# A change to a kernel

A Trainium2 kernel in raw Bass. Each change is traced through the code before it is run; then its result is given, and at the end why.

## The inputs

From the reference program:

~~~python
kernel_name = 'mk_adj_preln_d2_adj_r2_984c3d'
~~~

The reference program's inputs, by name, type and shape:

~~~text
x: float32 [32, 256, 128]
adj: float32 [256, 256]
L0_gnn_W1: float32 [256, 128]
L0_gnn_b1: float32 [256]
L0_gnn_g1: float32 [256]
L0_gnn_be1: float32 [256]
L0_gnn_W2: float32 [128, 256]
L0_gnn_b2: float32 [128]
L0_gnn_g2: float32 [128]
L0_gnn_be2: float32 [128]
L1_gnn_Wg0: float32 [128, 128]
L1_gnn_bg0: float32 [128]
L1_gnn_Wg1: float32 [128, 128]
L1_gnn_bg1: float32 [128]
L1_gnn_Wih: float32 [4, 512, 128]
L1_gnn_Whh: float32 [4, 512, 128]
L1_gnn_bih: float32 [4, 512]
L1_gnn_bhh: float32 [4, 512]
~~~

## The kernel

This version passes the check below. Parts that the changes do not touch are left out, as marked.

~~~python
import concourse.bass as bass
from concourse import mybir
from contextlib import ExitStack
F32 = mybir.dt.float32
F32R = mybir.dt.float32r
ALU = mybir.AluOpType
ACT = mybir.ActivationFunctionType
AX = mybir.AxisListType
P = 128
KIB = 1024
def gnn_lstm_kernel(nc, x, adj, W1, b1, g1, be1, W2, b2, g2, be2,
                    Wg0, bg0, Wg1, bg1, Wih, Whh, bih, bhh, out):
    B, N, D = x.shape
    TT = N // P
    HH = W1.shape[0] // P
    GB = 4
    NG = B // GB
    GC = GB * N
    BANK = 512
    CHUNKS = NG // 2
    CB = 2 * GB
    SKIP = Wih.shape[0]
    GATES = Wih.shape[1] // P
    RG = TT * GB
    EPS = 1e-5
    R_B1, R_G1, R_BE1 = 0, HH, 2 * HH
    R_B2, R_G2, R_BE2 = 3 * HH, 3 * HH + 1, 3 * HH + 2
    R_BIH = 3 * HH + 3
    R_BHH = R_BIH + SKIP * GATES
    ROWS = R_BHH + SKIP * GATES
    ctx = ExitStack()
    with ctx:
        base = -(-nc.sbuf_base // 64) * 64
        def row_bytes(shape):
            n = 4
            for d in shape[1:]:
                n *= d
            return n
        def at(name, shape, dt, offset):
            return nc.alloc_sbuf_tensor_at(name, shape, dt, offset=base + offset)
        NMAT = 2 * SKIP - 1
        HALF = NG // 2
# ... lines 43 to 45 left out
        z1 = at("z1", [P, HH, NG, GC], F32, AT_Z)
        h_hi = at("h_hi", [P, NG, GC], F32R, AT_Z)
        h_lo = at("h_lo", [P, NG, GC], F32R, AT_Z + 32 * KIB)
        z2 = at("z2", [P, NG, GC], F32, AT_Z2)
        agg_hi = at("agg_hi", [P, 2, GC], F32R, AT_Z2)
# ... lines 51 to 67 left out
        cell = at("cell", [P, HALF, BANK], F32, AT_Z2 + 16 * KIB)
        h_sum = at("h_sum", [P, 2, GC], F32, AT_Z2 + 24 * KIB)
        wl_hi = at("wl_hi", [P, NMAT, GATES, P], F32R, AT_WL)
        wl_lo = at("wl_lo", [P, NMAT, GATES, P], F32R, AT_WL + NMAT * 2 * KIB)
# ... lines 72 to 83 left out
        raw_1 = at("raw_1", [P, HH, D], F32, AT_Z + 52 * KIB)
        ahat_t = at("ahat_t", [P, TT, N], F32, AT_Z + 54 * KIB)
        lnst1 = at("lnst1", [P, CHUNKS, 2 * RG, 6], F32, AT_Z + 60 * KIB)
        lnt1 = at("lnt1", [P, CHUNKS, 6, 2 * RG], F32, AT_Z + 62 * KIB)
        raw_l = at("raw_l", [P, NMAT, GATES, D], F32, AT_R)
        small = {"at": AT_SMALL}
        def sb(name, shape, dt=F32):
            t = at(name, shape, dt, small["at"])
            small["at"] += -(-row_bytes(shape) // 32) * 32
            return t
        ident = sb("ident", [P, P])
        ident_r = sb("ident_r", [P, P], F32R)
        adj_hi = sb("adj_hi", [P, TT, N], F32R)
        adj_lo = sb("adj_lo", [P, TT, N], F32R)
        wg_hi = sb("wg_hi", [P, 2, P], F32R)
        wg_lo = sb("wg_lo", [P, 2, P], F32R)
        bg_r = sb("bg_r", [P, 2, P], F32R)
        rs_rows = sb("rs_rows", [P, N], F32R)
        vec = sb("vec", [P, ROWS])
        lbias = sb("lbias", [P, SKIP * GATES])
        mv = sb("mv", [P, 3, 2])
        sc_a = sb("sc_a", [P, 3])
        sh_a = sb("sh_a", [P, 3])
        deg = sb("deg", [P, 5, TT])
        bnt = sb("bnt", [P, 4, HH])
        powers = sb("powers", [P, 2 * RG])
        lnst = sb("lnst", [P, 2, RG, 6])
        lnt = sb("lnt", [P, 2, 6, RG])
        rstd1 = sb("rstd1", [P, CHUNKS, 2 * RG])
        shift1 = sb("shift1", [P, CHUNKS, 2 * RG])
        rstd = sb("rstd", [P, 2, RG])
        shift = sb("shift", [P, 2, RG])
        ps = ctx.enter_context(nc.psum_tensor("ps", [P, 8, BANK], F32))
        def both(first):
            return ps[:, first:first + 2, :].rearrange("p a c -> p (a c)")
        def sem(name):
            return ctx.enter_context(nc.semaphore(name))
        ld_adj, ld_w1, ld_w, ld_vec, ld_bg, ld_lstm = (sem(n) for n in ("ld_adj", "ld_w1", "ld_w", "ld_vec", "ld_bg", "ld_lstm"))
        LOADS = [(0, GB), (GB, GB)] + [(c * CB, CB) for c in range(1, CHUNKS)]
        ld_x = [sem(f"ld_x{n}") for n in range(len(LOADS))]
        x_landed = sem("x_landed")
        const_ready = sem("const_ready")
        setup_ps = sem("setup_ps")
        setup_sb = sem("setup_sb")
        rs_ps = sem("rs_ps")
        rs_read = sem("rs_read")
        ident_ready = sem("ident_ready")
        wl_ps, wl_head, wl_done = sem("wl_ps"), sem("wl_head"), sem("wl_done")
        step = sem("step")
        pstep = sem("pstep")
        var_ready, root_ready = sem("var_ready"), sem("root_ready")
        st_ready, stat_ready = sem("st_ready"), sem("stat_ready")
        n_act = sem("n_act")
        agg_ps, agg_head, agg_tail = (sem(n) for n in ("agg_ps", "agg_head", "agg_tail"))
        z1_ps, z1_sb = sem("z1_ps"), sem("z1_sb")
        bn1_ready, bn2_ready = sem("bn1_ready"), sem("bn2_ready")
        hid_ready, z2_ps, z2_sb = sem("hid_ready"), sem("z2_ps"), sem("z2_sb")
        y_ready, y_ps, x1_ready = sem("y_ready"), sem("y_ps"), sem("x1_ready")
        n_ready, n_head, n_tail = sem("n_ready"), sem("n_head"), sem("n_tail")
        agg2_ps, agg2_head, agg2_tail = (sem(n) for n in ("agg2_ps", "agg2_head", "agg2_tail"))
        r_ps, r_head, r_tail = sem("r_ps"), sem("r_head"), sem("r_tail")
        u_ps, u_head, u_tail = sem("u_ps"), sem("u_head"), sem("u_tail")
        h_ps, h_head, h_tail = sem("h_ps"), sem("h_head"), sem("h_tail")
        gates_ps = sem("gates_ps")
        ig_ready, f_ready, o_ready = sem("ig_ready"), sem("f_ready"), sem("o_ready")
        c_ready, tc_ready, h_done = sem("c_ready"), sem("tc_ready"), sem("h_done")
        sum_ready, last_sum_ready = sem("sum_ready"), sem("last_sum_ready")
        out_ps, row_ready = sem("out_ps"), sem("row_ready")
        out_done = sem("out_done")
        def act_tiles(g):
            return RG // 2 if g < 2 else RG // 4
        LN_ROWS = [(first // CB, slice(first % CB // GB * RG, (first % CB + graphs) // GB * RG)) for first, graphs in LOADS]
        STEPS = []
        for w in range(1, SKIP + 1):
            count = N // w
            parts = -(-count * GB // BANK)
            for s in range(w):
                for c in range(parts):
                    STEPS.append((w, s, c * (count // parts), count // parts))
        LAST = len(STEPS) - 1
        BEHIND = (0, 0, 0, 0)
        TURN = (0, 1, 2, 3)
        ROWS_AFTER, ROWS_APART = 5, 2
        ORDER, due, units = [], [], 0
        rounds = (NG // HALF) * len(STEPS)
        for r in range(rounds + max(BEHIND)):
            for q in TURN:
                if 0 <= r - BEHIND[q] < rounds:
                    turn, n = divmod(r - BEHIND[q], len(STEPS))
                    ORDER.append((turn * HALF + q, n))
                    units += 1
                    if due and due[0][1] <= units:
                        ORDER.append((due.pop(0)[0], None))
                        due = [(g, max(at_unit, units + ROWS_APART)) for g, at_unit in due]
                    if n == LAST:
                        due.append((turn * HALF + q, units + ROWS_AFTER))
                        due.sort()
        AT_END = [g for g, _ in due]
        ORDER += [(g, None) for g in AT_END]
        assert [g for g, n in ORDER if n is None] == list(range(NG))
        UNIT = {}
        for g, n in ORDER:
            if n is not None:
                UNIT[g, n] = len(UNIT)
        def row_banks(g):
            if g in AT_END:
                first = 2 * (AT_END.index(g) % 4)
                return first, first + 1
            return 1, 5
        LAST_G = NG - 1
        SUMS = 2
        def slot_done(g, n):
            if n:
                return UNIT[g, n - 1] + 1
            return UNIT[g - HALF, LAST] + 1 if g >= HALF else 0
        def seq(t, g, w, s, first, count):
            v = t[:, g, :].rearrange("p (t b) -> p t b", b=GB)
            lo = first * w + s
            return v[:, lo:lo + (count - 1) * w + 1:w, :]
        block = ctx.enter_context(nc.Block())
        @block.sync
        def _(sp):
            def load_x(n):
                first, graphs = LOADS[n]
                for t in range(TT):
                    sp.dma_start(x_row[:, t, first:first + graphs, :],
                                 x[first:first + graphs, t * P:(t + 1) * P, :].rearrange("b p d -> p b d")
                                 ).then_inc(ld_x[n], 16)
            sp.dma_start(raw_a[:, :, :], adj.rearrange("(t p) m -> p t m", p=P)).then_inc(ld_adj, 16)
            load_x(0)
            load_x(1)
            sp.dma_start(raw_1[:, :, :], W1.rearrange("(k p) d -> p k d", p=P)).then_inc(ld_w1, 16)
            for n in range(2, len(LOADS)):
                load_x(n)
            for n in range(len(LOADS)):
                sp.wait_ge(ld_x[n], 16 * TT)
                sp.sem_inc(x_landed, 1)
            sp.dma_start(raw_2[:, :], W2).then_inc(ld_w, 16)
            sp.dma_start(raw_g[:, 0, :], Wg0).then_inc(ld_w, 16)
            sp.dma_start(raw_g[:, 1, :], Wg1).then_inc(ld_w, 16)
            for w in range(SKIP):
                sp.dma_start(raw_l[:, w, :, :], Wih[w].rearrange("(q p) d -> p q d", p=P)).then_inc(ld_lstm, 16)
            for w in range(1, SKIP):
                sp.dma_start(raw_l[:, SKIP + w - 1, :, :], Whh[w].rearrange("(q p) d -> p q d", p=P)).then_inc(ld_lstm, 16)
            sp.wait_ge(const_ready, 5)
            for q in (0, 32, 64):
                for layer, v in ((0, bg0), (1, bg1)):
                    sp.dma_start(raw_bg[q:q + 1, layer, :], v.rearrange("(k p) -> k p", p=P)).then_inc(ld_bg, 16)
            with sp.Fori(0, NG) as g:
                for t in range(TT):
                    sp.wait_ge(row_ready, g * TT + (t + 1))
                    sp.dma_start(out[bass.ds(g * GB, GB), t * P:(t + 1) * P, :].rearrange("b p d -> p b d"),
                                 x_row[:, t, bass.ds(g * GB, GB), :]).then_inc(out_done, 16)
            sp.wait_ge(out_done, 16 * TT * NG)
        @block.gpsimd
        def _(pool):
            pool.memset(ident[:, :], 0.0).then_inc(const_ready, 1)
            pool.wait_ge(const_ready, 1)
            pool.affine_select(out=ident[:, :], in_=ident[:, :], compare_op=ALU.not_equal, fill=1.0,
                               base=0, pattern=[[-1, P]], channel_multiplier=1).then_inc(const_ready, 1)
            pool.memset(raw_bg[:, :, :], 0.0).then_inc(const_ready, 1)
            pool.memset(ones[:, :], 1.0).then_inc(const_ready, 1)
            pool.memset(rs_rows[:, :].bitcast(F32), 0.0).then_inc(const_ready, 1)
            pool.memset(powers[:, :], -0.5).then_inc(const_ready, 1)
            pool.wait_ge(const_ready, 6)
            links = {"value": 0}
            def link(instruction):
                links["value"] = links["value"] + 1
                instruction.then_inc(pstep, 1)
                pool.wait_ge(pstep, links["value"])
            def root(n, dst, v):
                pool.wait_ge(var_ready, n + 1)
                pool.tensor_tensor(dst, v, powers[:, 0:v.shape[-1]], ALU.pow).then_inc(root_ready, 1)
            def layernorm_stats(n, stats, temps, rstd_, shift_):
                even, odd = stats[:, :, 1], stats[:, :, 4]
                mean2, diff, both_, sq, v4, less_mean2 = temps
                half_r = both_
                pool.wait_ge(st_ready, n + 1)
                pool.tensor_tensor(mean2, even, odd, ALU.add)
                pool.tensor_tensor(diff, even, odd, ALU.subtract)
                link(pool.tensor_tensor(both_, stats[:, :, 2], stats[:, :, 5], ALU.add))
                pool.tensor_tensor(sq, diff, diff, ALU.mult)
                pool.tensor_scalar(less_mean2, mean2, -1.0, None, ALU.mult)
                link(pool.tensor_scalar(v4, both_, 4.0 / D, 4.0 * EPS, ALU.mult, ALU.add))
                link(pool.tensor_tensor(v4, v4, sq, ALU.add))
                link(pool.tensor_tensor(half_r, v4, powers[:, 0:v4.shape[-1]], ALU.pow))
                pool.tensor_tensor(shift_, less_mean2, half_r, ALU.mult)
                pool.tensor_scalar(rstd_, half_r, 2.0, None, ALU.mult).then_inc(stat_ready, 1)
                pool.wait_ge(stat_ready, n + 1)
            def normalise(dst, n, g, rstd_, shift_):
                k = g % 2
                if g >= 2:
                    pool.wait_ge(n_head, n - 1)
                    pool.wait_ge(n_tail, n - 1)
                for m in range(RG - act_tiles(g)):
                    t, b = divmod(m, GB)
                    last = pool.tensor_scalar(dst[:, k, t, b, :], x_row[:, t, g * GB + b, :],
                                              rstd_[:, m:m + 1], shift_[:, m:m + 1], ALU.mult, ALU.add)
                last.then_inc(n_ready, 1)
            root(0, deg[:, 4, :], deg[:, 3, :])
            for n, (first, graphs) in enumerate(LOADS):
                c, rows = LN_ROWS[n]
                layernorm_stats(n, lnst1[:, c, rows, :], [lnt1[:, c, t, rows] for t in range(6)],
                                rstd1[:, c, rows], shift1[:, c, rows])
                for g in range(first // GB, (first + graphs) // GB):
                    rows = slice(g % 2 * RG, (g % 2 + 1) * RG)
                    normalise(normed, g, g, rstd1[:, c, rows], shift1[:, c, rows])
            root(1, bnt[:, 1, 0:HH], bnt[:, 0, 0:HH])
            root(2, bnt[:, 1, 0:1], bnt[:, 0, 0:1])
            for g in range(NG):
                k = g % 2
                layernorm_stats(len(LOADS) + g, lnst[:, k, :, :], [lnt[:, k, t, :] for t in range(6)], rstd[:, k, :], shift[:, k, :])
                normalise(normed2, NG + g, g, rstd[:, k, :], shift[:, k, :])
            for g in range(LAST_G):
                pool.wait_ge(h_done, UNIT[g, LAST] + 1)
                if g >= SUMS:
                    pool.wait_ge(out_ps, g - SUMS + 1)
                pool.tensor_tensor(h_sum[:, g % SUMS, :], h_hi[:, g, :].bitcast(F32), h_lo[:, g, :].bitcast(F32),
                                   ALU.add).then_inc(sum_ready, 1)
        @block.tensor
        def _(pe):
            def three(dst, w_hi, w_lo, m_hi, m_lo, start, stop):
                pe.matmul(dst, w_hi, m_hi, start=start, stop=False, skip_group_check=True)
                pe.matmul(dst, w_hi, m_lo, start=False, stop=False, skip_group_check=True)
                return pe.matmul(dst, w_lo, m_hi, start=False, stop=stop, skip_group_check=True)
            def aggregate(k, a_hi, a_lo, done):
                for b in range(GB):
                    for m in range(TT):
                        rows = slice((m * GB + b) * D, (m * GB + b + 1) * D)
                        last = three(ps[:, 2 * k + b // 2, (b % 2) * N:(b % 2 + 1) * N], s_hi[:, k, rows], s_lo[:, k, rows],
                                     a_hi[:, m, :], a_lo[:, m, :], m == 0 and b % 2 == 0, m == TT - 1)
                last.then_inc(done, 1)
            pe.wait_ge(const_ready, 5)
            pe.wait_ge(ld_adj, 16)
            for m in range(TT):
                for n in range(TT):
                    last = pe.transpose(ps[:, 0, m * N + n * P:m * N + (n + 1) * P],
                                        raw_a[:, n, m * P:(m + 1) * P], ident[:, :])
            last.then_inc(setup_ps, 1)
            pe.wait_ge(ld_w1, 16)
            for k in range(HH):
                last = pe.transpose(ps[:, 1, k * P:(k + 1) * P], raw_1[:, k, :], ident[:, :])
            last.then_inc(setup_ps, 1)
            pe.wait_ge(setup_sb, 2)
            for m in range(TT):
                for n in range(TT):
                    last = pe.transpose(ps[:, 4, m * N + n * P:m * N + (n + 1) * P],
                                        a_norm[:, n, m * P:(m + 1) * P], ident[:, :])
            last.then_inc(setup_ps, 1)
            pe.wait_ge(setup_sb, 3)
            with pe.Fori(0, CHUNKS) as i:
                for k in range(2):
                    pe.wait_ge(n_tail, 2 * i + k + 1)
                    pe.wait_ge(agg_tail, 2 * i + k + 1)
                    aggregate(k, ahat_hi, ahat_lo, agg_ps)
                for k in range(2):
                    pe.wait_ge(agg_tail, 2 + 2 * i + k + 1)
                    for hh in range(HH):
                        pe.wait_ge(z1_sb, 2 * (2 * i + k) + hh + 1)
                        for c in range(2):
                            cols = slice(c * BANK, (c + 1) * BANK)
                            last = three(ps[:, 4 + 2 * hh + c, :], w1_hi[:, hh, :], w1_lo[:, hh, :],
                                         agg_hi[:, k, cols], agg_lo[:, k, cols], True, True)
                        last.then_inc(z1_ps, 1)
            pe.wait_ge(ld_vec, 16 * 8)
            pe.wait_ge(z1_sb, 2 + 2 * NG)
            pe.transpose(ps[:, 5, 0:ROWS], raw_v[:, :], ident[0:ROWS, 0:ROWS]).then_inc(setup_ps, 1)
            pe.wait_ge(ld_w, 48)
            for k in range(HH):
                last = pe.transpose(ps[:, 6, k * P:(k + 1) * P], raw_2[:, k * P:(k + 1) * P], ident[:, :])
            last.then_inc(setup_ps, 1)
            for m in range(TT):
                last = pe.matmul(ps[:, 7, 0:N], ones[:, :], adj_t[:, m, :], start=m == 0, stop=m == TT - 1)
            last.then_inc(rs_ps, 1)
            def transpose_lstm(first, count):
                for n in range(first, first + count):
                    for q in range(GATES):
                        last = pe.transpose(ps[:, n % 4, q * P:(q + 1) * P], raw_l[:, n, q, :], ident[:, :])
                    last.then_inc(wl_ps, 1)
            pe.wait_ge(ld_lstm, 16 * NMAT)
            transpose_lstm(0, 4)
            pe.wait_ge(setup_sb, 4)
            pe.wait_ge(rs_read, 1)
            with pe.Fori(0, CHUNKS) as i:
                for k in range(2):
# ... lines 369 to 378 left out
            def rows_again(k, bank):
                for t in range(TT):
                    for b in range(GB):
                        last = pe.transpose(ps[:, bank + t, b * D:(b + 1) * D],
                                            y_col[:, k, b * N + t * P:b * N + (t + 1) * P], ident[:, :])
                last.then_inc(y_ps, 1)
# ... lines 385 to 390 left out
            def graph_layers(i, rows_too):
                def rows_ahead(k):
                    if rows_too:
                        pe.wait_ge(y_ready, 2 * i + 4 + k + 1)
                        pe.wait_ge(h_tail, 2 * i + k + 1)
                        rows_again(k, 4 + 2 * k)
                for k in range(2):
                    pe.wait_ge(n_tail, NG + 2 * i + k + 1)
                    aggregate(k, adj_hi, adj_lo, agg2_ps)
                    if k == 0:
                        rows_ahead(0)
                for k in range(2):
                    pe.wait_ge(agg2_tail, 2 * i + k + 1)
                    for c in range(2):
                        dst = ps[:, 2 * k + c, :]
                        for n in range(2):
                            pe.matmul(dst[:, n * N:(n + 1) * N], bg_r[:, 0, :], rs_rows[:, :], start=n == 0, stop=False,
                                      skip_group_check=True)
                        cols = slice(c * BANK, (c + 1) * BANK)
                        last = three(dst, wg_hi[:, 0, :], wg_lo[:, 0, :], s_hi[:, k, cols], s_lo[:, k, cols], False, True)
                    last.then_inc(r_ps, 1)
                    if k == 0:
                        rows_ahead(1)
                for k in range(2):
                    pe.wait_ge(r_tail, 2 * i + k + 1)
                    if rows_too:
                        pe.wait_ge(x1_ready, 2 * i + 4 + k + 1)
                    else:
                        pe.wait_ge(h_tail, 2 * i + k + 1)
                    for n in range(GB * TT):
                        cols = slice(n * P, (n + 1) * P)
                        dst = ps[:, 4 + 2 * k + n // 4, (n % 4) * P:(n % 4 + 1) * P]
                        pe.matmul(dst, r_hi[:, k, cols], wg_hi[:, 1, :], start=True, stop=False, skip_group_check=True)
                        pe.matmul(dst, r_hi[:, k, cols], wg_lo[:, 1, :], start=False, stop=False, skip_group_check=True)
                        last = pe.matmul(dst, r_lo[:, k, cols], wg_hi[:, 1, :], start=False, stop=True, skip_group_check=True)
                    last.then_inc(u_ps, 1)
                for k in range(2):
                    pe.wait_ge(u_tail, 2 * i + k + 1)
                    for c in range(2):
                        for n in range(2):
                            pe.matmul(ps[:, 4 + 2 * k + c, n * N:(n + 1) * N], bg_r[:, 1, :], rs_rows[:, :],
                                      start=n == 0, stop=False, skip_group_check=True)
                    for b in range(GB):
                        for m in range(TT):
                            cols = slice(b * N + m * P, b * N + (m + 1) * P)
                            last = three(ps[:, 4 + 2 * k + b // 2, (b % 2) * N:(b % 2 + 1) * N],
                                         s_hi[:, k, cols], s_lo[:, k, cols],
                                         adj_hi[:, m, :], adj_lo[:, m, :], False, m == TT - 1)
                    last.then_inc(h_ps, 1)
            with pe.Fori(0, CHUNKS - 2) as i:
                graph_layers(i, True)
            for i in range(CHUNKS - 2, CHUNKS):
                graph_layers(i, False)
            def unit(k, g, n):
                w, s, first, count = STEPS[n]
                cols, q = count * GB, g % HALF
                x_hi, x_lo = (seq(t, g, w, s, first, count) for t in (h_hi, h_lo))
                gates = (0, 2, 1, 3) if s else (0, 2, 3)
                if s == 0 and w > 1:
                    pe.wait_ge(h_done, slot_done(g, n))
                for f in gates:
                    last = three(ps[:, 4 * k + f, 0:cols], wl_hi[:, w - 1, f, :], wl_lo[:, w - 1, f, :],
                                 x_hi, x_lo, True, s == 0)
                if s:
                    pe.wait_ge(h_done, slot_done(g, n))
                    m_hi, m_lo = mid_hi[:, q, 0:cols], mid_lo[:, q, 0:cols]
                    for f in gates:
                        last = three(ps[:, 4 * k + f, 0:cols], wl_hi[:, SKIP + w - 2, f, :],
                                     wl_lo[:, SKIP + w - 2, f, :], m_hi, m_lo, False, True)
                last.then_inc(gates_ps, 1)
            def rows_out(g):
                if g == LAST_G:
                    pe.wait_ge(last_sum_ready, 1)
                else:
                    pe.wait_ge(sum_ready, g + 1)
                v = h_sum[:, g % SUMS, :].rearrange("p (t b) -> p b t", b=GB)
                for t in range(TT):
                    for b in range(GB):
                        last = pe.transpose(ps[:, row_banks(g)[t], b * D:(b + 1) * D], v[:, b, t * P:(t + 1) * P], ident[:, :])
                last.then_inc(out_ps, 1)
            held = {}
            for g, n in ORDER:
                if n is None:
                    banks_ = row_banks(g)
                else:
                    k = UNIT[g, n] % 2
                    banks_ = [4 * k + f for f in ((0, 1, 2, 3) if STEPS[n][1] else (0, 2, 3))]
                units_read = max((held[bank][0] for bank in banks_ if bank in held), default=0)
                rows_read = max((held[bank][1] for bank in banks_ if bank in held), default=0)
                if units_read:
                    pe.wait_ge(o_ready, units_read)
                if rows_read:
                    pe.wait_ge(row_ready, TT * rows_read)
                if n is None:
                    rows_out(g)
                else:
                    if UNIT[g, n] < 2:
                        pe.wait_ge(h_tail, 2 + (NG if UNIT[g, n] else 1))
                    unit(k, g, n)
                for bank in banks_:
                    unit_, rows_ = held.get(bank, (0, 0))
                    held[bank] = (unit_, g + 1) if n is None else (UNIT[g, n] + 1, rows_)
        @block.scalar
        def _(act):
            act.sem_inc(z1_sb, 2)
            for row, v in ((R_B1, b1), (R_G1, g1), (R_BE1, be1)):
                act.dma_start(raw_v[row:row + HH, :], v.rearrange("(k p) -> k p", p=P)).then_inc(ld_vec, 16)
            for row, v in ((R_B2, b2), (R_G2, g2), (R_BE2, be2)):
                act.dma_start(raw_v[row:row + 1, :], v.rearrange("(k p) -> k p", p=P)).then_inc(ld_vec, 16)
            for row, v in ((R_BIH, bih), (R_BHH, bhh)):
                act.dma_start(raw_v[row:row + SKIP * GATES, :], v.rearrange("w (q p) -> (w q) p", p=P)).then_inc(ld_vec, 16)
            def normalise(dst, n, i, k, rstd_, shift_, tiles):
                for m in range(RG - tiles, RG):
                    t, b = divmod(m, GB)
                    last = act.activation(dst[:, k, t, b, :], x_row[:, t, i * CB + (k * GB + b), :], ACT.Identity,
                                          bias=shift_[:, m:m + 1], scale=rstd_[:, m:m + 1])
                last.then_inc(n_act, 1)
                act.wait_ge(n_act, n + 1)
            def normalise_1(i, k, tiles):
                n = 2 * i + k
                rows = slice(k * RG, (k + 1) * RG)
                normalise(normed, n, i, k, rstd1[:, i, rows], shift1[:, i, rows], tiles)
            def normalise_2(i, k, tiles):
                n = 2 * i + k
                act.wait_ge(stat_ready, len(LOADS) + n + 1)
                normalise(normed2, NG + n, i, k, rstd[:, k, :], shift[:, k, :], tiles)
            def rows_head(src, n, k):
                act.wait_ge(n_ready, n + 1)
                act.activation(s_hi[:, k, :], src[:, k, :, :, :].rearrange("p t b d -> p (t b d)"),
                               ACT.Relu).then_inc(n_head, 1)
            for k in range(2):
                act.wait_ge(stat_ready, k + 1)
                normalise_1(0, k, act_tiles(k))
                rows_head(normed, k, k)
            def first_half(i, more):
                def hidden(k, hh):
                    act.wait_ge(z1_ps, 2 * (2 * i + k) + hh + 1)
                    act.activation(z1[:, hh, 2 * i + k, :], both(4 + 2 * hh), ACT.Copy).then_inc(z1_sb, 1)
                def next_tiles(k):
                    act.wait_ge(stat_ready, i + 3)
                    act.wait_ge(n_tail, 2 * i + k + 1)
                    normalise_1(i + 1, k, act_tiles(2))
# ... lines 533 to 549 left out
            def lstm_head(n, bank):
                act.wait_ge(wl_ps, n + 1)
                act.activation(wl_hi[:, n, :, :].rearrange("p q c -> p (q c)"), bank, ACT.Copy).then_inc(wl_head, 1)
# ... lines 553 to 563 left out
            def batchnormed(i, k):
                if i:
                    act.wait_ge(y_ps, 2 * i + k - 1)
                act.activation(y_col[:, k, :], z2[:, 2 * i + k, :], ACT.Identity,
                               bias=sh_a[:, 2:3], scale=sc_a[:, 2:3]).then_inc(y_ready, 1)
            def graph_layers(i, more, batch_too):
# ... lines 570 to 580 left out
                for k in range(2):
# ... lines 582 to 586 left out
                    if more:
                        rows_head(normed2, NG + 2 * i + 2 + k, k)
                    act.activation(h_hi[:, 2 * i + k, :].rearrange("p (t b) -> p t b", b=GB),
                                   both(4 + 2 * k).rearrange("p (b t) -> p t b", b=GB), ACT.Relu).then_inc(h_head, 1)
            for i in range(2):
# ... lines 592 to 600 left out
            def tanh_c(u, q, cols):
                act.wait_ge(c_ready, u + 1)
                act.activation(gate[:, q, 2, 0:cols], cell[:, q, 0:cols], ACT.Tanh).then_inc(tc_ready, 1)
            before = None
            for g, n in ORDER:
                if n is None:
                    continue
                w, s, first, count = STEPS[n]
                cols, q, u = count * GB, g % HALF, UNIT[g, n]
                if before and slot_done(g, n) == u:
                    tanh_c(*before)
                    before = None
                for f in (0, 2, 1, 3) if s else (0, 2, 3):
                    if f == 0:
                        act.wait_ge(gates_ps, u + 1)
                        if slot_done(g, n):
                            act.wait_ge(h_done, slot_done(g, n))
                    col = (w - 1) * GATES + f
                    last = act.activation(gate[:, q, f, 0:cols], ps[:, 4 * (u % 2) + f, 0:cols],
                                          ACT.Tanh if f == 2 else ACT.Sigmoid, bias=lbias[:, col:col + 1])
                    if f == 2:
                        last.then_inc(ig_ready, 1)
                        if before:
                            tanh_c(*before)
                    elif f == 1:
                        last.then_inc(f_ready, 1)
                last.then_inc(o_ready, 1)
                before = (u, q, cols)
            tanh_c(*before)
        @block.vector
        def _(dve):
# ... lines 632 to 634 left out
            def link(instruction):
                links["value"] = links["value"] + 1
                instruction.then_inc(step, 1)
                dve.wait_ge(step, links["value"])
            def split(head, tail, src):
                link(dve.tensor_copy(head, src))
                return dve.tensor_tensor(tail, src, head.bitcast(F32), ALU.subtract)
            def rows_tail(src, n, k):
                dve.wait_ge(n_head, n + 1)
                dve.scalar_tensor_tensor(out=s_lo[:, k, :], in0=src[:, k, :, :, :].rearrange("p t b d -> p (t b d)"),
                                         scalar=0.0, in1=s_hi[:, k, :].bitcast(F32), op0=ALU.max,
                                         op1=ALU.subtract).then_inc(n_tail, 1)
            def row_stats(i, k):
                for t in range(TT):
                    for b in range(GB):
                        last = dve.bn_stats(lnst[:, k, t * GB + b, :], x_row[:, t, i * CB + (k * GB + b), :])
                last.then_inc(st_ready, 1)
            def batchnorm_affine(n, stats, first, width, rows, done):
# ... lines 653 to 657 left out
                scale, shift_ = sc_a[:, first:first + width], sh_a[:, first:first + width]
                dve.tensor_scalar(v, var, EPS, None, ALU.add).then_inc(var_ready, 1)
                if n == 1:
                    dve.wait_ge(setup_ps, 4)
                    link(dve.tensor_copy(vec[:, :], ps[:, 5, 0:ROWS]))
                bias, gamma, beta = (vec[:, r:r + width] for r in rows)
                link(dve.tensor_tensor(mu, mean, bias, ALU.add))
                link(dve.tensor_tensor(d, bias, mu, ALU.subtract))
                dve.wait_ge(root_ready, n + 1)
                link(dve.tensor_tensor(scale, root, gamma, ALU.mult))
                link(dve.tensor_tensor(d, d, scale, ALU.mult))
                dve.tensor_tensor(shift_, d, beta, ALU.add).then_inc(done, 1)
            row, col, diag, total, dinv = (deg[:, k, :] for k in range(5))
            dve.wait_ge(const_ready, 5)
# ... lines 672 to 682 left out
            link(dve.reduce_sum(col, adj_t[:, :, :], axis=AX.X))
            link(dve.scalar_tensor_tensor(out=total, in0=row, scalar=1.0, in1=col, op0=ALU.add, op1=ALU.add))
            dve.tensor_tensor(total, total, diag, ALU.subtract).then_inc(var_ready, 1)
            link(dve.tensor_copy(a_norm[:, :, :], raw_a[:, :, :]))
            for t in range(TT):
                block_ = slice(t * P, (t + 1) * P)
                last = dve.tensor_tensor(a_norm[:, t, block_], a_norm[:, t, block_], ident[:, :], ALU.add)
            link(last)
            dve.wait_ge(root_ready, 1)
# ... lines 692 to 694 left out
            def load_stats(n, c, first, graphs):
                dve.wait_ge(x_landed, n)
                for b in range(first, first + graphs):
                    for t in range(TT):
                        m = (b // GB * TT + t) * GB + b % GB
                        last = dve.bn_stats(lnst1[:, c, m, :], x_row[:, t, c * CB + b, :])
                return last
# ... lines 702 to 715 left out
                def hidden_stats(k, hh):
                    dve.wait_ge(z1_sb, 2 + 2 * (2 * i + k) + hh + 1)
                    for c in range(2):
                        dve.bn_stats(st1[:, hh, 2 * (2 * i + k) + c, :],
                                     z1[:, hh, 2 * i + k, c * BANK:(c + 1) * BANK]).then_inc(step, 1)
# ... lines 721 to 751 left out
            dve.tensor_copy(bg_r[64:65, :, :], bg_l[64:65, :, :].bitcast(F32))
            dve.tensor_tensor(lbias[:, :], vec[:, R_BIH:R_BIH + SKIP * GATES], vec[:, R_BHH:R_BHH + SKIP * GATES], ALU.add)
            dve.tensor_copy(ident_r[:, :], ident[:, :])
            split(adj_hi[:, :, :], adj_lo[:, :, :], adj_t[:, :, :])
            dve.wait_ge(ld_w, 48)
            split(wg_hi[:, :, :], wg_lo[:, :, :], raw_g[:, :, :])
            def lstm_tail(n, bank):
                dve.wait_ge(wl_head, n + 1)
                dve.tensor_tensor(wl_lo[:, n, :, :].rearrange("p q c -> p (q c)"), bank,
                                  wl_hi[:, n, :, :].rearrange("p q c -> p (q c)").bitcast(F32),
                                  ALU.subtract).then_inc(wl_done, 1)
# ... lines 763 to 777 left out
            def add_rows(i, k, bank):
                dve.wait_ge(y_ps, 2 * i + k + 1)
                g4 = x_row[:, :, bass.ds(i * CB + k * GB, GB), :]
                dve.tensor_tensor(g4, ps[:, bank:bank + 2, :].rearrange("p t (b d) -> p t b d", b=GB), g4,
                                  ALU.add).then_inc(x1_ready, 1)
            def graph_layers(i, more, rows_too):
                for k in range(2):
                    dve.wait_ge(agg2_head, 2 * i + k + 1)
                    dve.tensor_tensor(s_lo[:, k, :], both(2 * k), s_hi[:, k, :].bitcast(F32),
                                      ALU.subtract).then_inc(agg2_tail, 1)
                    if more and k == 0:
                        row_stats(i + 1, 0)
                if rows_too:
                    add_rows(i + 2, 0, 4)
                for k in range(2):
                    dve.wait_ge(r_head, 2 * i + k + 1)
                    dve.scalar_tensor_tensor(out=r_lo[:, k, :], in0=both(2 * k), scalar=0.0,
                                             in1=r_hi[:, k, :].bitcast(F32), op0=ALU.max,
                                             op1=ALU.subtract).then_inc(r_tail, 1)
                    if rows_too and k == 0:
                        add_rows(i + 2, 1, 6)
                if more:
                    row_stats(i + 1, 1)
                for k in range(2):
                    dve.wait_ge(u_head, 2 * i + k + 1)
                    dve.tensor_tensor(s_lo[:, k, :], both(4 + 2 * k), s_hi[:, k, :].bitcast(F32),
                                      ALU.subtract).then_inc(u_tail, 1)
                for k in range(2):
                    if more:
                        rows_tail(normed2, NG + 2 * i + 2 + k, k)
                    dve.wait_ge(h_head, 2 * i + k + 1)
                    head = h_hi[:, 2 * i + k, :].rearrange("p (t b) -> p t b", b=GB)
                    dve.scalar_tensor_tensor(out=h_lo[:, 2 * i + k, :].rearrange("p (t b) -> p t b", b=GB),
                                             in0=both(4 + 2 * k).rearrange("p (b t) -> p t b", b=GB), scalar=0.0,
                                             in1=head.bitcast(F32), op0=ALU.max, op1=ALU.subtract).then_inc(h_tail, 1)
            for k in range(2):
                add_rows(0, k, 4 + 2 * k)
                dve.wait_ge(x1_ready, k + 1)
                row_stats(0, k)
            for k in range(2):
                add_rows(1, k, 2 * k)
            dve.wait_ge(x1_ready, 4)
            for k in range(2):
                rows_tail(normed2, NG + k, k)
            with dve.Fori(0, CHUNKS - 2) as i:
                graph_layers(i, True, True)
            graph_layers(CHUNKS - 2, True, False)
            graph_layers(CHUNKS - 1, False, False)
            def count(instruction):
                links["value"] = links["value"] + 1
                instruction.then_inc(step, 1)
                return links["value"]
            def h_product(g, n):
                o_, tc_ = (gate[:, g % HALF, f, 0:STEPS[n][3] * GB] for f in (3, 2))
                dve.wait_ge(tc_ready, UNIT[g, n] + 1)
                return count(dve.tensor_tensor(o_, o_, tc_, ALU.mult))
            def h_parts(g, n):
                w, s, first, windows = STEPS[n]
                q = g % HALF
                h_ = gate[:, q, 3, 0:windows * GB]
                if s < w - 1:
                    return mid_hi[:, q, 0:windows * GB], mid_lo[:, q, 0:windows * GB], h_
                hi, lo = (seq(t, g, w, s, first, windows) for t in (h_hi, h_lo))
                return hi, lo, h_.rearrange("p (t b) -> p t b", b=GB)
            def finish(g, n):
                h_there = h_product(g, n)
                hi, lo, h_ = h_parts(g, n)
                dve.wait_ge(step, h_there)
                head_there = count(dve.tensor_copy(hi, h_))
                dve.wait_ge(step, head_there)
                dve.tensor_tensor(lo, h_, hi.bitcast(F32), ALU.subtract).then_inc(h_done, 1)
            def add_result(g):
                dve.wait_ge(out_ps, g + 1)
                for t, bank in enumerate(row_banks(g)):
                    rows = x_row[:, t, g * GB:(g + 1) * GB, :]
                    dve.tensor_tensor(rows, ps[:, bank, :].rearrange("p (b d) -> p b d", b=GB), rows,
                                      ALU.add).then_inc(row_ready, 1)
            before = None
            forgets = 0
            for g, n in ORDER:
                if n is None:
                    if before and g in AT_END:
                        finish(*before)
                        before = None
                        dve.wait_ge(h_done, UNIT[LAST_G, LAST] + 1)
                        dve.wait_ge(out_ps, LAST_G - SUMS + 1)
                        dve.tensor_tensor(h_sum[:, LAST_G % SUMS, :], h_hi[:, LAST_G, :].bitcast(F32),
                                          h_lo[:, LAST_G, :].bitcast(F32), ALU.add).then_inc(last_sum_ready, 1)
                    add_result(g)
                    continue
                w, s, first, windows = STEPS[n]
                q, cols, u = g % HALF, windows * GB, UNIT[g, n]
                if before and slot_done(g, n) == u:
                    finish(*before)
                    before = None
                i_, f_, g_ = (gate[:, q, f, 0:cols] for f in range(3))
                c_ = cell[:, q, 0:cols]
                dve.wait_ge(ig_ready, u + 1)
                if s == 0:
                    dve.tensor_tensor(c_, i_, g_, ALU.mult).then_inc(c_ready, 1)
                else:
                    dve.tensor_tensor(i_, i_, g_, ALU.mult)
                if before:
                    h_there = h_product(*before)
                    hi, lo, h_ = h_parts(*before)
                if s:
                    forgets += 1
                    dve.wait_ge(f_ready, forgets)
                    kept_there = count(dve.tensor_tensor(f_, f_, c_, ALU.mult))
                if before:
                    dve.wait_ge(step, h_there)
                    head_there = count(dve.tensor_copy(hi, h_))
                if s:
                    dve.wait_ge(step, kept_there)
                    dve.tensor_tensor(c_, i_, f_, ALU.add).then_inc(c_ready, 1)
                if before:
                    dve.wait_ge(step, head_there)
                    dve.tensor_tensor(lo, h_, hi.bitcast(F32), ALU.subtract).then_inc(h_done, 1)
                before = (g, n)
            if before:
                finish(*before)
_INS = ['x', 'adj', 'L0_gnn_W1', 'L0_gnn_b1', 'L0_gnn_g1', 'L0_gnn_be1', 'L0_gnn_W2', 'L0_gnn_b2', 'L0_gnn_g2',
        'L0_gnn_be2', 'L1_gnn_Wg0', 'L1_gnn_bg0', 'L1_gnn_Wg1', 'L1_gnn_bg1', 'L1_gnn_Wih', 'L1_gnn_Whh',
        'L1_gnn_bih', 'L1_gnn_bhh']
def kernel(**inputs):
    import numpy as _np
    import concourse.bacc as _bacc
    from concourse import mybir as _mybir
    from concourse.bass_utils import run_bass_kernel_spmd as _run
    nc = _bacc.Bacc("TRN2", target_bir_lowering=False, num_devices=1)
    arrays, args = {}, []
    for name in _INS:
        a = _np.ascontiguousarray(inputs[name])
        arrays[f"in_{name}_dram"] = a
        args.append(nc.dram_tensor(f"in_{name}_dram", a.shape, _mybir.dt.from_np(a.dtype), kind="ExternalInput").ap())
    shape = arrays["in_x_dram"].shape
    args.append(nc.dram_tensor("out_0_dram", shape, _mybir.dt.from_np(_np.dtype("float32")), kind="ExternalOutput").ap())
    gnn_lstm_kernel(nc, *args)
    r = _run(nc, [arrays], core_ids=[0])
    return r.results[0]["out_0_dram"]
~~~

## The check

Each version is built for the chip and then run in the instruction-level simulator with its race detector on. The run must end, and the outputs must be finite and agree with the reference within bounds. A version can fail by a data race, a semaphore race, a deadlock, NaN or inf, wrong values, a read of memory that it has not written, or a refusal by the build. The simulator fills memory that was never written with NaN and refuses most reads of bytes that still belong to an earlier tile.

## Change 1, to the kernel above

~~~diff
--- before.py
+++ after.py
@@ -147,7 +147,7 @@
         gates_ps = sem("gates_ps")
         ig_ready, f_ready, o_ready = sem("ig_ready"), sem("f_ready"), sem("o_ready")
         c_ready, tc_ready, h_done = sem("c_ready"), sem("tc_ready"), sem("h_done")
-        sum_ready, last_sum_ready = sem("sum_ready"), sem("last_sum_ready")
+        sum_ready = sem("sum_ready")
         out_ps, row_ready = sem("out_ps"), sem("row_ready")
         out_done = sem("out_done")
         def act_tiles(g):
@@ -294,12 +294,6 @@
                 k = g % 2
                 layernorm_stats(len(LOADS) + g, lnst[:, k, :, :], [lnt[:, k, t, :] for t in range(6)], rstd[:, k, :], shift[:, k, :])
                 normalise(normed2, NG + g, g, rstd[:, k, :], shift[:, k, :])
-            for g in range(LAST_G):
-                pool.wait_ge(h_done, UNIT[g, LAST] + 1)
-                if g >= SUMS:
-                    pool.wait_ge(out_ps, g - SUMS + 1)
-                pool.tensor_tensor(h_sum[:, g % SUMS, :], h_hi[:, g, :].bitcast(F32), h_lo[:, g, :].bitcast(F32),
-                                   ALU.add).then_inc(sum_ready, 1)
         @block.tensor
         def _(pe):
             def three(dst, w_hi, w_lo, m_hi, m_lo, start, stop):
@@ -459,10 +453,7 @@
                                      wl_lo[:, SKIP + w - 2, f, :], m_hi, m_lo, False, True)
                 last.then_inc(gates_ps, 1)
             def rows_out(g):
-                if g == LAST_G:
-                    pe.wait_ge(last_sum_ready, 1)
-                else:
-                    pe.wait_ge(sum_ready, g + 1)
+                pe.wait_ge(sum_ready, g + 1)
                 v = h_sum[:, g % SUMS, :].rearrange("p (t b) -> p b t", b=GB)
                 for t in range(TT):
                     for b in range(GB):
@@ -846,6 +837,12 @@
                 head_there = count(dve.tensor_copy(hi, h_))
                 dve.wait_ge(step, head_there)
                 dve.tensor_tensor(lo, h_, hi.bitcast(F32), ALU.subtract).then_inc(h_done, 1)
+            def sum_parts(g):
+                dve.wait_ge(h_done, UNIT[g, LAST] + 1)
+                if g >= SUMS:
+                    dve.wait_ge(out_ps, g - SUMS + 1)
+                dve.tensor_tensor(h_sum[:, g % SUMS, :], h_hi[:, g, :].bitcast(F32), h_lo[:, g, :].bitcast(F32),
+                                  ALU.add).then_inc(sum_ready, 1)
             def add_result(g):
                 dve.wait_ge(out_ps, g + 1)
                 for t, bank in enumerate(row_banks(g)):
@@ -854,21 +851,27 @@
                                       ALU.add).then_inc(row_ready, 1)
             before = None
             forgets = 0
+            finished, summed, added = 0, 0, 0
             for g, n in ORDER:
+                while summed < min(finished, added + SUMS):
+                    sum_parts(summed)
+                    summed += 1
                 if n is None:
                     if before and g in AT_END:
                         finish(*before)
                         before = None
-                        dve.wait_ge(h_done, UNIT[LAST_G, LAST] + 1)
-                        dve.wait_ge(out_ps, LAST_G - SUMS + 1)
-                        dve.tensor_tensor(h_sum[:, LAST_G % SUMS, :], h_hi[:, LAST_G, :].bitcast(F32),
-                                          h_lo[:, LAST_G, :].bitcast(F32), ALU.add).then_inc(last_sum_ready, 1)
+                        finished += 1
+                        while summed < min(finished, added + SUMS):
+                            sum_parts(summed)
+                            summed += 1
                     add_result(g)
+                    added += 1
                     continue
                 w, s, first, windows = STEPS[n]
                 q, cols, u = g % HALF, windows * GB, UNIT[g, n]
                 if before and slot_done(g, n) == u:
                     finish(*before)
+                    finished += before[1] == LAST
                     before = None
                 i_, f_, g_ = (gate[:, q, f, 0:cols] for f in range(3))
                 c_ = cell[:, q, 0:cols]
@@ -893,6 +896,7 @@
                 if before:
                     dve.wait_ge(step, head_there)
                     dve.tensor_tensor(lo, h_, hi.bitcast(F32), ALU.subtract).then_inc(h_done, 1)
+                    finished += before[1] == LAST
                 before = (g, n)
             if before:
                 finish(*before)
~~~

### Trace

1. The diff, hunk by hunk.
 - (a) Semaphore `last_sum_ready` goes; `sum_ready` stays.
 - (b) The Pool loop over `range(LAST_G)` goes, with its waits on `h_done` and `out_ps`, its writes of `h_sum` and its `sum_ready` increments.
 - (c) `rows_out` on the tensor queue waits `sum_ready >= g + 1` for every g.
 - (d) New Vector helper `sum_parts(g)`: waits on `h_done` and `out_ps`, reads `h_hi`/`h_lo`, writes `h_sum[:, g % SUMS]`, increments `sum_ready`.
 - (e) Counters `finished, summed, added` and a `while` at the head of each ORDER entry; the AT_END branch loses the special last sum.
 - (f) Two `finished += before[1] == LAST`, one after an early `finish`, one after the inline `lo` subtract.

2. Sizes. `both` reshapes two banks to 1024 columns against `GC`, so N = 256 and TT = 2. `TURN = (0, 1, 2, 3)` and the ORDER assertion over `range(NG)`, with two turns of HALF, give HALF = 4, NG = 8. `transpose_lstm(0, 4)` needs NMAT of at least 4; take SKIP = 3, NMAT = 5. STEPS: w=1 gives two entries of 128, w=2 two of 128, w=3 three of 85. That is 7 steps, LAST = 6. A larger SKIP lengthens each turn without altering the pattern at its end.

3. ORDER by hand. Turn 0 is units 0 to 27, `UNIT[q, n] = 4n + q`, so `UNIT[0..3, 6]` = 24..27. After (0,6) the count is 25 and group 0 is due at 30; groups 1, 2, 3 at 31, 32, 33. (5,0) makes the count 30, so (0,None) follows unit 29. ROWS_APART then puts (1,None) after unit 31, (2,None) after 33, (3,None) after 35. In turn 1, `UNIT[4+q, n] = 28 + 4n + q`; the last units are 52..55, the count ends at 56, and the due points start at 58. So AT_END = [4,5,6,7].

4. Does the early-finish branch ever run? `slot_done(g, n) == u` compares u − 3 with u (for n=0 of groups 4 to 7: 25 against 28, for example), and for groups 0 to 3 at n=0 it is 0, when at u=0 `before` is None. It never matches, so every unit is finished inline in the next unit's trip, except unit 55.

5. First sums. Unit 25 finishes (0,6): `finished` = 1. At the head of unit 26, `min(1, 0+2)` = 1, so `sum_parts(0)` waits `h_done >= 25`. Vector has issued increments for units 0..24, exactly 25, so the wait can be met. Unit 26 finishes (1,6); the head of unit 27 emits `sum_parts(1)` with `h_done >= 26`, again exactly issued. Units 27 and 28 finish (2,6) and (3,6), while the limit stays at `0+2` = 2.

6. Middle trips. The (0,None) entry: PE waits `sum_ready >= 1`, met before unit 26 on Vector. `add_result(0)` waits `out_ps >= 1`; `added` = 1. Head of unit 30: `min(4, 3)` = 3, `sum_parts(2)` waits `h_done >= 27` (29 issued) and `out_ps >= 1`, already waited for. After (1,None), `added` = 2 and the head of unit 32 emits `sum_parts(3)` with `out_ps >= 2`. PE's (2,None), after unit 33, needs `sum_ready >= 3`; (3,None) needs 4. Both were issued on Vector before the units that PE places ahead of those entries complete there. `added` ends at 4.

7. Last trips. Unit 53 finishes (4,6): `finished` = 5. Head of 54: `min(5, 6)`, `sum_parts(4)` waits `h_done >= 53`, `out_ps >= 3`. Head of 55: `sum_parts(5)` waits 54 and 4. Unit 55 finishes (6,6): `finished` = 7. At (4,None) the head sees `min(7, 6)` = 6, nothing. The AT_END branch finishes (7,6), `finished` = 8, limit `min(8, 6)` = 6, nothing. `add_result(4)` waits `out_ps >= 5`; PE's `rows_out(4)` needs `sum_ready >= 5`, present. `added` = 5, so (5,None) emits `sum_parts(6)` with `h_done >= 55`, `out_ps >= 5`. Then `add_result(5)` waits 6, from `rows_out(5)` with sum 6 present. At (6,None), `sum_parts(7)` waits `h_done >= 56`, `out_ps >= 6`; then `add_result(6)` needs `rows_out(6)`, whose `sum_ready >= 7` came from `sum_parts(6)`. At (7,None) sum 8 is present. All eight are summed; no sum is skipped.

8. Could Vector hold PE or ACT in a cycle? Each `out_ps` value in `sum_parts(g)` is g − 1, and the limit `added + SUMS` means `add_result(g - 2)` has already waited for g − 1. These waits are free. PE's bank waits in `rows_out(6)` want `row_ready >= 8` for bank 5 (group 3), given by `add_result(3)` long before; the other AT_END waits on `o_ready` concern ACT, which waits on no sum. ACT's final `tanh_c` needs only `c_ready` of unit 55, issued before Vector's `finish`. No cycle.

9. Is `h_sum` racing between slots? Slot 0 takes g = 0, 2, 4, 6. Rewriting it for g waits `out_ps >= g - 1`, which fires on the last transpose of `rows_out(g - 2)`. PE matmuls complete in program order by the Trainium skill's TensorE page, so all its reads are done. `rows_out` waits on an increment attached to the add itself.

10. Same-engine reads on Vector: the Trainium skill's VectorE page warns that the drain does not make a read-after-write safe without a semaphore. `sum_parts` reads `h_lo` right after its write, yet waits `h_done`, carried by that `lo` subtract. The `hi` copy was waited through `step` (`head_there`) before that subtract. Column 255 and earlier windows come from lower h_done counts. The wait closes this.

11. What did Pool's removed waits order? Pool had no work after that loop, and nothing else waits on it. `h_sum` sits at AT_Z2 + 24 KiB inside z2. Pool was ordered there through `h_done`, a Vector increment, and in `sum_parts` Vector itself waits for the same `h_done` value, which gives it that history. Pool's earlier normed2 writes reach Vector through `n_ready`, ACT, `n_head`. Other aliases lie in left-out lines; the printed lines show none.

12. Semaphores and operands. `sum_ready` now has one incrementer, Vector, eight increments in order; `h_done` still only Vector; `out_ps` only PE. No printed use of `last_sum_ready` remains. The add has the same operands as the removed Vector last sum: F32 bitcasts in SBUF, all starting at partition 0, so the different-quadrant hang does not apply. `before` is a tuple at both new counters, and after AT_END it is None, so the trailing `finish` stays unused.

13. Weighing. Counts, slots and waits all agree, with no fault met on any schedule. The riskiest access is the write of `h_sum[:, 0]` for g = 6 beside PE's reads for g = 4, closed by `dve.wait_ge(out_ps, g - SUMS + 1)`, and the fresh `h_lo` read, closed by `dve.wait_ge(h_done, UNIT[g, LAST] + 1)`. The forecast is that the version passes.

Verdict before the run: it passes the check (chance of passing: 94 in 100).

### Result

The version passed the check. It also gave the right result on a Trainium2 chip.

## Why change 1 passed

A near version deadlocked:

~~~text
DeadlockException: Deadlock detected!
simulate(): machine quiescent with 19 timeline(s) still parked — deadlock:
  core 0 I-2303: parked on SemWait { wait: SyncWait { sync_type: semaphore, id: 165, ant_name: Some("row_ready"), wait_mode: sem_ge_imm, wait_value: Some(2), wait_reg: None }, receive_overhead_ns: 12 }
  core 0 I-3934: parked on SemWait { wait: SyncWait { sync_type: semaphore, id: 160, ant_name: Some("c_ready"), wait_mode: sem_ge_imm, wait_value: Some(46), wait_reg: None }, receive_overhead_ns: 8 }
[cut]
~~~

From that version to this one:

~~~diff
--- before.py
+++ after.py
@@ -852,11 +852,19 @@
             before = None
             forgets = 0
+            finished, summed, added = 0, 0, 0
             for g, n in ORDER:
+                while summed < min(finished, added + SUMS):
+                    sum_parts(summed)
+                    summed += 1
                 if n is None:
                     if before and g in AT_END:
                         finish(*before)
                         before = None
-                        sum_parts(LAST_G)
+                        finished += 1
+                        while summed < min(finished, added + SUMS):
+                            sum_parts(summed)
+                            summed += 1
                     add_result(g)
+                    added += 1
                     continue
                 w, s, first, windows = STEPS[n]
@@ -864,4 +872,5 @@
                 if before and slot_done(g, n) == u:
                     finish(*before)
+                    finished += before[1] == LAST
                     before = None
                 i_, f_, g_ = (gate[:, q, f, 0:cols] for f in range(3))
@@ -888,6 +897,5 @@
                     dve.wait_ge(step, head_there)
                     dve.tensor_tensor(lo, h_, hi.bitcast(F32), ALU.subtract).then_inc(h_done, 1)
-                    if before[1] == LAST:
-                        sum_parts(before[0])
+                    finished += before[1] == LAST
                 before = (g, n)
             if before:
~~~

The weak place is where Vector emits a sum in its in-order queue. `sum_parts(g)` waits `out_ps >= g - 1`, which PE gives in `rows_out(g - 2)`. The line that keeps this safe is `while summed < min(finished, added + SUMS):`. With it, `add_result(g - 2)`, which waits for the same `out_ps` value, always stands earlier on Vector.

The near version called `sum_parts(before[0])` as soon as a group finished. The message's `c_ready` value 46 fits SKIP = 4 (11 steps), so groups 0 to 3 end at units 40 to 43. In unit 44's trip, Vector signals c_ready 45, finishes group 3 and then waits `out_ps >= 2`. That comes from `rows_out(1)`, which reuses banks 1 and 5, so PE first waits `row_ready` 2. `add_result(0)`, which gives it, stands behind the blocked sum, after unit 45. ACT then waits in `tanh_c` for c_ready 46, unit 45. The message names only the semaphores and values, so likely I-2303 is that PE wait and I-3934 that ACT wait.

In this version `sum_parts(3)` comes only after `add_result(1)`. The rule comes from the code: an in-order queue must not wait on an event that needs its own later instruction. The run on the chip also gave the right result.

The trace in hindsight. The forecast was right. Step 8 decided it: "`added + SUMS` means `add_result(g - 2)` has already waited for g − 1". Step 3 rests on step 2's guess, "take SKIP = 3, NMAT = 5"; the near run's value 46 fits SKIP = 4, NMAT = 7. So "Turn 0 is units 0 to 27" is likely 0 to 43, and "the last units are 52..55" is 84..87. Row entries fall after units 45, 47, 49 and 51; step 5's `h_done >= 25` becomes 41, and the unit numbers in steps 4, 6, 7 and 8 shift likewise. Step 10's "Column 255 and earlier windows come from lower h_done counts" also rests on that guess: with SKIP = 4 the step LAST itself writes windows 3, 7, ..., 255, and the same `h_done` wait covers them. Step 8 leaves out that `rows_out(4)` too waits for `row_ready >= 8`, for bank 1, which `add_result(3)` also gives. The order argument is unchanged, and AT_END is still groups 4 to 7. Step 11's doubt about aliases in left-out lines is settled by the result only as far as the race detector and this chip run reach.

To carry over. When moving work that waits for another engine's buffer release onto an in-order queue, check that whatever the release depends on, bank releases included, is not issued later on that same queue.
